# A change to a kernel

A Trainium2 kernel in Tile. Each change is traced through the code before it is run; then its result is given, and at the end why.

## The inputs

From the reference program:

~~~python
kernel_name = 'mk_perceiver_d1_seqx_r2_46bd22'
~~~

The reference program's inputs, by name, type and shape:

~~~text
x: float32 [16, 64, 2048]
ctx_4096: float32 [16, 1601, 2048]
L0_xattn_conv_w: float32 [1, 2, 7]
L0_xattn_bn_gamma: float32 [1]
L0_xattn_bn_beta: float32 [1]
L0_attn_wq: float32 [2048, 2048]
L0_attn_wk: float32 [2048, 512]
L0_attn_wv: float32 [2048, 512]
L0_attn_wo: float32 [2048, 2048]
L0_ffn_gate_w: float32 [8, 2048]
L0_ffn_base_w: float32 [2048, 2048]
L0_ffn_base_b: float32 [2048]
L0_ffn_lora_A: float32 [8, 16, 2048]
L0_ffn_lora_B: float32 [8, 2048, 16]
~~~

## The kernel

This version passes the check below. Lines that stand in the diff are not repeated here, as marked.

~~~python
from contextlib import ExitStack
import numpy as np
import concourse.bass as bass
import concourse.tile as tile
# ... lines 5 to 10 stand in the diff
P = 128
B, S, D = 16, 64, 2048
T = B * S
NC = D // P
# ... lines 15 to 22 stand in the diff
PAD = -3.0e38
C_ID, C_COS, C_SIN, C_MASK, C_SHIFT = 0, 128, 192, 256, 320
N_SHIFT = 390
N_CONST = C_SHIFT + N_SHIFT
def constants():
    c = np.zeros((P, N_CONST), np.float32)
    c[:, C_ID:C_ID + P] = np.eye(P, dtype=np.float32)
    freqs = np.float32(1.0) / np.float32(10000.0) ** (
# ... lines 31 to 44 stand in the diff
    nc = tc.nc
# ... lines 46 to 88 stand in the diff
        nc.scalar.dma_start(out=gsb, in_=gamma.partition_broadcast(P))
        bsb = gp.tile([P, 1], F32, name="bsb")
        nc.scalar.dma_start(out=bsb, in_=beta.partition_broadcast(P))
# ... lines 92 to 98 stand in the diff
                else:
                    nc.vector.scalar_tensor_tensor(
                        band[:, ch, :], shift, w, band[:, ch, :], ALU.mult, ALU.add)
# ... lines 102 to 110 stand in the diff
                    nc.sync.dma_start(out=c[:, :CTX], in_=cT[b, k * P:(k + 1) * P, :])
                    nc.gpsimd.memset(c[:, CTX:], BIG)
                    m8 = tp.tile([P, 4, 8], F32, tag="m8", name=f"m8_{b}_{k}")
                    for r in range(4):
                        nc.vector.max(out=m8[:, r, :], in_=c)
                        nc.vector.match_replace(
                            out=c, in_to_replace=m8[:, r, :], in_values=c, imm_value=GONE)
                    last = tp.tile([P, 72], F32, tag="last", name=f"last_{b}_{k}")
                    nc.scalar.copy(last[:, :S], c[:, :S])
# ... lines 120 to 131 stand in the diff
            v = pooled[:, 1, side, :, :]
            nc.vector.tensor_scalar(v, v, 1.0 / S, S / n, ALU.mult, ALU.mult)
        pz = bank("pz")
        pz4 = pz.rearrange("p (s k b) -> p s k b", s=2, k=NC)
        for ch in range(2):
            nc.tensor.matmul(pz4, band[:, ch, P:2 * P], pooled[:, ch, :, :, :],
                             start=(ch == 0), stop=False)
        for ch in range(2):
            nc.tensor.matmul(pz4[:, :, :NC - 1, :], band[:, ch, :P], pooled[:, ch, :, 1:, :],
# ... lines 141 to 147 stand in the diff
        stat = gp.tile([P, 2, 2], F32, name="stat")
        for what in range(2):
            if what == 0:
                nc.vector.tensor_reduce(part, g2, AX.X, ALU.add)
            else:
                sq = gp.tile([P, 2, NC * B], F32, name="sq")
                for side in range(2):
                    nc.vector.tensor_scalar(
                        g2[:, side, :], g2[:, side, :], stat[:, 0, side:side + 1], None,
                        ALU.subtract)
                nc.vector.tensor_tensor(sq, g2, g2, ALU.mult)
                nc.vector.tensor_reduce(part, sq, AX.X, ALU.add)
            pst = bank(f"pst_{what}")
            nc.tensor.matmul(pst[:, :2], mean_w, part, start=True, stop=True)
            nc.vector.tensor_scalar(stat[:, what, :], pst[:, :2], 1.0 / 16, None, ALU.mult)
        rs = gp.tile([P, 2], F32, name="rs")
        nc.scalar.activation(rs, stat[:, 1, :], AF.Sqrt, bias=eps)
        nc.vector.reciprocal(rs, rs)
        for side in range(2):
            g = g2[:, side, :]
# ... lines 168 to 371 stand in the diff
    import concourse.bacc as bacc
    from concourse.bass_utils import run_bass_kernel_spmd
    a = np.asarray
    ins = {
        "xT": a(x).reshape(T, D).T,
        "cT": a(ctx_4096).transpose(0, 2, 1),
        "cst": constants(),
# ... lines 379 to 388 stand in the diff
        "la": blocks(a(L0_ffn_lora_A).reshape(E * R, D).T)[0],
        "lb": a(L0_ffn_lora_B).transpose(0, 2, 1).reshape(E * R, D),
    }
    nc = bacc.Bacc("TRN2", target_bir_lowering=False, num_devices=1)
    arrays, args = {}, []
    for name, v in ins.items():
        arrays[f"in_{name}_dram"] = v = np.ascontiguousarray(v)
        args.append(nc.dram_tensor(f"in_{name}_dram", v.shape, mybir.dt.from_np(v.dtype),
                                   kind="ExternalInput").ap())
    args.append(nc.dram_tensor("out_0_dram", (D, T), F32, kind="ExternalOutput").ap())
    with tile.TileContext(nc) as tc:
        block_kernel(tc, *args)
    r = run_bass_kernel_spmd(nc, [arrays], core_ids=[0])
    return np.ascontiguousarray(r.results[0]["out_0_dram"].T).reshape(B, S, D)
~~~

## The check

Each version is built for the chip and then run in the instruction-level simulator with its race detector on. The run must end, and the outputs must be finite and agree with the reference within bounds. A version can fail by a data race, a semaphore race, a deadlock, NaN or inf, wrong values, a read of memory that it has not written, or a refusal by the build. The simulator fills memory that was never written with NaN and refuses most reads of bytes that still belong to an earlier tile. Tile gives a tile its slot at its first write; tiles of one tag take their slots in the order in which the code first writes them, while other ready work may be reordered; a deadlock over slots is found when the kernel is built.

## Change 1, to the kernel above

~~~diff
--- before.py
+++ after.py
@@ -5,6 +5,8 @@
 from concourse import mybir
 from concourse._compat import with_exitstack
 F32 = mybir.dt.float32
+F32R = mybir.dt.float32r
+U8 = mybir.dt.uint8
 AF = mybir.ActivationFunctionType
 ALU = mybir.AluOpType
 AX = mybir.AxisListType
@@ -15,8 +17,12 @@
 CTX = 1601
 K_TOP = 38
 HD, NH, NKV = 64, 32, 8
+REPS = NH // NKV
+KP = NKV // 2
 E, R = 8, 16
 HALF = T // 2
+HB = B // 2
+CK = 4
 EPS = 1e-5
 BIG = float(np.finfo(np.float32).max)
 GONE = float(np.finfo(np.float32).min)
@@ -31,14 +37,13 @@
         np.arange(0, HD, 2, dtype=np.float32) / np.float32(HD))
     ang = np.outer(np.arange(S, dtype=np.float32), freqs.astype(np.float32)).astype(np.float32)
     c[:, C_COS:C_COS + S] = np.tile(np.cos(ang).T, (4, 1))
-    c[:, C_SIN:C_SIN + S] = np.tile(np.sin(ang).T, (4, 1))
+    sin = np.sin(ang).T
+    c[:, C_SIN:C_SIN + S] = np.concatenate([-sin, sin, -sin, sin])
     q = np.arange(P)[:, None] % S
     c[:, C_MASK:C_MASK + S] = np.where(np.arange(S)[None, :] > q, np.float32(-1e30), np.float32(0))
     p = np.arange(P)
     c[p, C_SHIFT + p + 131] = 1.0
     return c
-def halves():
-    return [(h, slice(h * HALF, (h + 1) * HALF)) for h in range(2)]
 @with_exitstack
 def block_kernel(ctx: ExitStack, tc: tile.TileContext, xT, cT, cst, cw, gamma, beta,
                  wq, wk, wv, wo, gw, bw, bb, la, lb, outT):
@@ -46,43 +51,31 @@
     PSUM = bass.MemoryType.PSUM
     const = ctx.enter_context(tc.tile_pool(name="const", bufs=1))
     big = ctx.enter_context(tc.tile_pool(name="big", bufs=1))
-    ps = ctx.enter_context(tc.tile_pool(name="ps", bufs=8, space=PSUM))
+    kvp = ctx.enter_context(tc.tile_pool(name="kvp", bufs=1))
+    psj = ctx.enter_context(tc.tile_pool(name="psj", bufs=4, space=PSUM))
+    psa = ctx.enter_context(tc.tile_pool(name="psa", bufs=4, space=PSUM))
     dram = ctx.enter_context(tc.tile_pool(name="dram", bufs=1, space=bass.MemoryType.DRAM))
     def bank(name):
-        return ps.tile([P, 512], F32, tag="ps", name=name)
+        return psa.tile([P, 512], F32, tag="psa", name=name)
+    def jbank(name):
+        return psj.tile([P, 512], F32, tag="psj", name=name)
     mean_w = const.tile([P, P], F32, name="mean_w")
     nc.vector.memset(mean_w, 1.0 / D)
     eps = const.tile([P, 1], F32, name="eps")
     nc.vector.memset(eps, EPS)
-    x1_d = dram.tile([NC, P, T], F32, name="x1_d")
-    def layernorm(pool, dst, src, nm):
-        mean = pool.tile([P, T], F32, tag="ln_mean", name=f"mean_{nm}")
-        rstd = pool.tile([P, T], F32, tag="ln_rstd", name=f"rstd_{nm}")
-        pm = [bank(f"pm_{nm}_{h}") for h, _ in halves()]
-        for k in range(NC):
-            for h, cols in halves():
-                nc.tensor.matmul(pm[h], mean_w, src[:, k, cols], start=(k == 0), stop=(k == NC - 1))
-        for h, cols in halves():
-            nc.scalar.copy(mean[:, cols], pm[h])
-        pv = [bank(f"pv_{nm}_{h}") for h, _ in halves()]
-        for k in range(NC):
-            eng = nc.gpsimd if k % 2 else nc.vector
-            eng.tensor_tensor(dst[:, k, :], src[:, k, :], mean, ALU.subtract)
-            sq = pool.tile([P, T], F32, tag="ln_sq", name=f"sq_{nm}_{k}", bufs=2)
-            nc.scalar.activation(sq, dst[:, k, :], AF.Square)
-            for h, cols in halves():
-                nc.tensor.matmul(pv[h], mean_w, sq[:, cols], start=(k == 0), stop=(k == NC - 1))
-        for h, cols in halves():
-            nc.scalar.activation(rstd[:, cols], pv[h], AF.Sqrt, bias=eps)
-            nc.vector.reciprocal(rstd[:, cols], rstd[:, cols])
-        for k in range(NC):
-            eng = nc.gpsimd if k % 2 else nc.vector
-            eng.tensor_tensor(dst[:, k, :], dst[:, k, :], rstd, ALU.mult)
-    X = big.tile([P, NC, T], F32, tag="A", name="X")
-    F = big.tile([P, NC, T], F32, tag="B", name="F")
+    csb = const.tile([P, C_SHIFT], F32, name="csb")
+    nc.scalar.dma_start(out=csb, in_=cst[:, :C_SHIFT])
+    ident = csb[:, C_ID:C_ID + P]
+    mean0 = const.tile([P, T], F32, name="mean0")
+    std0 = const.tile([P, T], F32, name="std0")
+    rstds = const.tile([P, 2, HALF], F32, name="rstds")
+    gate = const.tile([P, 2, NC, B], F32, name="gate")
+    y_d = [dram.tile([NC, P, HALF], F32, name=f"y_d{h}") for h in range(2)]
+    X = [big.tile([P, NC, HALF], F32, tag=f"half{h}", name=f"X{h}") for h in range(2)]
+    M = kvp.tile([P, 2, NC, HALF], U8, tag="kv", name="M")
     with tc.tile_pool(name="gate", bufs=1) as gp:
-        csb = gp.tile([P, N_CONST], F32, name="csb")
-        nc.scalar.dma_start(out=csb, in_=cst)
+        band_c = gp.tile([P, N_SHIFT], F32, name="band_c")
+        nc.scalar.dma_start(out=band_c, in_=cst[:, C_SHIFT:])
         wsb = gp.tile([P, 14], F32, name="wsb")
         nc.scalar.dma_start(out=wsb, in_=cw.partition_broadcast(P))
         gsb = gp.tile([P, 1], F32, name="gsb")
@@ -92,7 +85,7 @@
         band = gp.tile([P, 2, 3 * P], F32, name="band")
         for ch in range(2):
             for t in range(7):
-                shift = csb[:, C_SHIFT + t:C_SHIFT + t + 3 * P]
+                shift = band_c[:, t:t + 3 * P]
                 w = wsb[:, ch * 7 + t:ch * 7 + t + 1]
                 if t == 0:
                     nc.vector.tensor_scalar(band[:, ch, :], shift, w, None, ALU.mult)
@@ -102,9 +95,30 @@
         pooled = gp.tile([P, 2, 2, NC, B], F32, name="pooled")
         with tc.tile_pool(name="ln1", bufs=1) as lnp, tc.tile_pool(name="top", bufs=2) as tp:
             for k in range(NC):
-                nc.scalar.dma_start(out=X[:, k, :], in_=xT[k * P:(k + 1) * P, :])
-            layernorm(lnp, X, X, "x")
+                for h in range(2):
+                    nc.scalar.dma_start(out=X[h][:, k, :],
+                                        in_=xT[k * P:(k + 1) * P, h * HALF:(h + 1) * HALF])
+            for h in range(2):
+                cols = slice(h * HALF, (h + 1) * HALF)
+                pm = bank(f"pm0_{h}")
+                for k in range(NC):
+                    nc.tensor.matmul(pm, mean_w, X[h][:, k, :], start=(k == 0), stop=(k == NC - 1))
+                nc.scalar.copy(mean0[:, cols], pm)
+                pv = bank(f"pv0_{h}")
+                for k in range(NC):
+                    nc.vector.tensor_tensor(X[h][:, k, :], X[h][:, k, :], mean0[:, cols],
+                                            ALU.subtract)
+                    sq = lnp.tile([P, HALF], F32, tag="sq", name=f"sq0_{h}_{k}", bufs=2)
+                    nc.scalar.activation(sq, X[h][:, k, :], AF.Square)
+                    nc.tensor.matmul(pv, mean_w, sq, start=(k == 0), stop=(k == NC - 1))
+                nc.scalar.activation(std0[:, cols], pv, AF.Sqrt, bias=eps)
+                rstd = lnp.tile([P, HALF], F32, tag="rstd0", name=f"rstd0_{h}")
+                nc.vector.reciprocal(rstd, std0[:, cols])
+                for k in range(NC):
+                    nc.vector.tensor_tensor(X[h][:, k, :], X[h][:, k, :], rstd, ALU.mult)
             for b in range(B):
+                h, b8 = divmod(b, HB)
+                cols = slice(b8 * S, (b8 + 1) * S)
                 sel = tp.tile([P, NC, 72], F32, tag="sel", name=f"sel_{b}")
                 for k in range(NC):
                     c = tp.tile([P, CTX + 2], F32, tag="c", name=f"c_{b}_{k}", bufs=4)
@@ -120,12 +134,14 @@
                     nc.vector.max(out=last[:, S:], in_=c)
                     nc.vector.match_replace(
                         out=sel[:, k, :], in_to_replace=last[:, S:], in_values=last, imm_value=GONE)
-                cols = slice(b * S, (b + 1) * S)
+                Xb = X[h][:, :, cols]
+                nc.vector.tensor_scalar(M[:, h, :, cols], sel[:, :, :S], GONE, None, ALU.is_equal)
+                f = tp.tile([P, NC, S], F32, tag="f", name=f"f_{b}", bufs=1)
                 nc.vector.scalar_tensor_tensor(
-                    F[:, :, cols], sel[:, :, :S], GONE, X[:, :, cols], ALU.is_equal, ALU.mult)
+                    f, sel[:, :, :S], GONE, Xb, ALU.is_equal, ALU.mult)
                 rest = tp.tile([P, NC, S], F32, tag="rest", name=f"rest_{b}", bufs=1)
-                nc.gpsimd.tensor_tensor(rest, X[:, :, cols], F[:, :, cols], ALU.subtract)
-                for side, src in ((0, F[:, :, cols]), (1, rest)):
+                nc.gpsimd.tensor_tensor(rest, Xb, f, ALU.subtract)
+                for side, src in ((0, f), (1, rest)):
                     nc.vector.tensor_reduce(pooled[:, 0, side, :, b], src, AX.X, ALU.max)
                     nc.vector.tensor_reduce(pooled[:, 1, side, :, b], src, AX.X, ALU.add)
         for side, n in ((0, K_TOP), (1, S - K_TOP)):
@@ -141,7 +157,6 @@
                              start=False, stop=False)
             nc.tensor.matmul(pz4[:, :, 1:, :], band[:, ch, 2 * P:], pooled[:, ch, :, :NC - 1, :],
                              start=False, stop=(ch == 1))
-        gate = gp.tile([P, 2, NC, B], F32, name="gate")
         g2 = gate.rearrange("p s k b -> p s (k b)")
         nc.vector.tensor_copy(g2, pz.rearrange("p (s n) -> p s n", s=2))
         part = gp.tile([P, 2], F32, name="part")
@@ -168,204 +183,327 @@
             nc.vector.tensor_scalar(g, g, rs[:, side:side + 1], gsb, ALU.mult, ALU.mult)
             nc.vector.tensor_scalar(g, g, bsb, 0.0, ALU.add, ALU.max)
         nc.scalar.activation(g2, g2, AF.Sigmoid)
-        with tc.tile_pool(name="apply", bufs=2) as ap:
+    nc.vector.tensor_tensor(gate[:, 0], gate[:, 0], gate[:, 1], ALU.subtract)
+    spool = ctx.enter_context(tc.tile_pool(name="spool", bufs=1))
+    wp = ctx.enter_context(tc.tile_pool(name="wp", bufs=3))
+    tp = ctx.enter_context(tc.tile_pool(name="tp", bufs=2))
+    def split(hi, lo, src):
+        nc.scalar.copy(hi, src)
+        nc.vector.tensor_tensor(lo, src, hi.bitcast(F32), ALU.subtract)
+    def weights(src, nm):
+        raw = wp.tile([P, 512], F32, tag="raw", name=f"w_{nm}", bufs=4)
+        nc.sync.dma_start(out=raw, in_=src)
+        hi = wp.tile([P, 512], F32R, tag="hi", name=f"wh_{nm}")
+        lo = wp.tile([P, 512], F32R, tag="lo", name=f"wl_{nm}")
+        split(hi, lo, raw)
+        return hi, lo
+    def product(out, w, x, start, stop):
+        nc.tensor.matmul(out, w[0], x[0], start=start, stop=False)
+        nc.tensor.matmul(out, w[0], x[1], start=False, stop=False)
+        nc.tensor.matmul(out, w[1], x[0], start=False, stop=stop)
+    def operand(h, nm):
+        return tuple(spool.tile([P, NC, HALF], F32R, tag=f"s{i}", name=f"s{i}_{nm}{h}")
+                     for i in range(2))
+    def project(wsrc, xs, nm, last=True):
+        out = jbank(f"pp_{nm}")
+        for c in range(NC // CK):
+            hi, lo = weights(wsrc[:, c * 512:(c + 1) * 512], f"{nm}_{c}")
+            for i in range(CK):
+                k = c * CK + i
+                cols = slice(i * P, (i + 1) * P)
+                product(out, (hi[:, cols], lo[:, cols]), (xs[0][:, k, :], xs[1][:, k, :]),
+                        k == 0, last and k == NC - 1)
+        return out
+    def mixed(h):
+        cols = slice(h * HALF, (h + 1) * HALF)
+        pm, pv = bank(f"pm1_{h}"), bank(f"pv1_{h}")
+        acc = [tp.tile([P, HALF], F32, tag=f"acc{i}", name=f"acc{i}_{h}", bufs=1) for i in range(2)]
+        for k in range(NC):
+            u = tp.tile([P, HALF], F32, tag="ta", name=f"u_{h}_{k}")
+            for b in range(HB):
+                bc = slice(b * S, (b + 1) * S)
+                g1, g0 = (gate[:, s, k, h * HB + b:h * HB + b + 1] for s in range(2))
+                if b < 4:
+                    nc.scalar.activation(u[:, bc], M[:, h, k, bc], AF.Identity, bias=g0, scale=g1)
+                else:
+                    nc.vector.tensor_scalar(u[:, bc], M[:, h, k, bc], g1, g0, ALU.mult, ALU.add)
+            nc.vector.tensor_tensor(u, u, std0[:, cols], ALU.add)
+            x = X[h][:, k, :]
+            nc.vector.tensor_tensor(x, x, u, ALU.mult)
+            sq = tp.tile([P, HALF], F32, tag="tb", name=f"sq1_{h}_{k}")
+            nc.scalar.activation(sq, x, AF.Square)
+            if h == 0:
+                nc.tensor.matmul(pm, mean_w, x, start=(k == 0), stop=(k == NC - 1))
+                nc.tensor.matmul(pv, mean_w, sq, start=(k == 0), stop=(k == NC - 1))
+            elif k == 0:
+                nc.gpsimd.tensor_copy(acc[0], x)
+                nc.gpsimd.tensor_copy(acc[1], sq)
+            else:
+                nc.gpsimd.tensor_tensor(acc[0], acc[0], x, ALU.add)
+                nc.vector.tensor_tensor(acc[1], acc[1], sq, ALU.add)
+        if h:
+            nc.tensor.matmul(pm, mean_w, acc[0], start=True, stop=True)
+            nc.tensor.matmul(pv, mean_w, acc[1], start=True, stop=True)
+        mean, rstd = std0[:, cols], rstds[:, h, :]
+        nc.scalar.copy(mean, pm)
+        t = tp.tile([P, HALF], F32, tag="ta", name=f"m2_{h}")
+        nc.vector.tensor_tensor(t, mean, mean, ALU.mult)
+        nc.vector.tensor_tensor(t, pv, t, ALU.subtract)
+        nc.scalar.activation(t, t, AF.Sqrt, bias=eps)
+        nc.vector.reciprocal(rstd, t)
+        nc.vector.tensor_tensor(mean0[:, cols], mean0[:, cols], mean, ALU.add)
+    def normed(h):
+        for k in range(NC):
+            x = X[h][:, k, :]
+            nc.vector.tensor_tensor(x, x, std0[:, h * HALF:(h + 1) * HALF], ALU.subtract)
+            nc.scalar.dma_start(out=y_d[h][k], in_=x)
+            nc.vector.tensor_tensor(x, x, rstds[:, h, :], ALU.mult)
+    def split_half(src, xs):
+        for k in range(NC):
+            split(xs[0][:, k, :], xs[1][:, k, :], src[:, k, :])
+    def split_heads(Q, xs):
+        for k in range(NC):
+            src = grouped(Q)[:, k // REPS, k % REPS // 2, :, k % 2, :]
+            split(*(v[:, k, :].rearrange("p (b s) -> p b s", s=S) for v in xs), src)
+    cosb, sinb = (csb[:, c:c + S].unsqueeze(1).to_broadcast([P, HB, S]) for c in (C_COS, C_SIN))
+    maskb = csb[:, C_MASK:C_MASK + S].unsqueeze(1).to_broadcast([P, HB, S])
+    def rotated(dst, p, nm):
+        sw = tp.tile([P, HALF], F32, tag="ta", name=f"sw_{nm}")
+        for i in range(4):
+            j = i ^ 1
+            nc.scalar.copy(sw[32 * i:32 * i + 32, :], p[32 * j:32 * j + 32, :])
+        t = tp.tile([P, HALF], F32, tag="tb", name=f"t_{nm}")
+        t, p, sw = (v.rearrange("p (b s) -> p b s", s=S) for v in (t, p, sw))
+        nc.vector.tensor_tensor(t, p, cosb, ALU.mult)
+        nc.gpsimd.tensor_tensor(sw, sw, sinb, ALU.mult)
+        nc.vector.tensor_tensor(dst, t, sw, ALU.add)
+    def keys_values(h, xs, both):
+        KV = kvp.tile([P, 2, 4, HALF], F32, tag="kv", name=f"KV{h}")
+        V, KT = KV[:, 0], KV[:, 1]
+        steps = [(0, 1)] if both else [(0,), (1,)]
+        for step in steps:
+            pk = [jbank(f"pk{h}_{m}") for m in range(4)] if 1 in step else None
+            pv = [(bank if both else jbank)(f"pv{h}_{m}") for m in range(4)] if 0 in step else None
             for k in range(NC):
-                xl = ap.tile([P, T], F32, tag="xl", name=f"xl_{k}", bufs=3)
-                nc.sync.dma_start(out=xl, in_=xT[k * P:(k + 1) * P, :])
-                rest = ap.tile([P, B, S], F32, tag="rest", name=f"rest2_{k}")
-                t = ap.tile([P, B, S], F32, tag="t", name=f"t_{k}")
-                x3 = X[:, k, :].rearrange("p (b c) -> p b c", b=B)
-                f3 = F[:, k, :].rearrange("p (b c) -> p b c", b=B)
-                ga = [gate[:, s, k, :].unsqueeze(2).to_broadcast([P, B, S]) for s in range(2)]
-                nc.gpsimd.tensor_tensor(rest, x3, f3, ALU.subtract)
-                nc.vector.tensor_tensor(t, f3, ga[0], ALU.mult)
-                nc.gpsimd.tensor_tensor(rest, rest, ga[1], ALU.mult)
-                nc.vector.tensor_tensor(t, t, rest, ALU.add)
-                nc.vector.tensor_tensor(x3, t, xl.rearrange("p (b c) -> p b c", b=B), ALU.add)
-                nc.sync.dma_start(out=x1_d[k], in_=X[:, k, :])
-    with tc.tile_pool(name="ln2", bufs=1) as lnp:
-        layernorm(lnp, X, X, "x1")
-    csb = const.tile([P, C_SHIFT], F32, name="csb2")
-    nc.scalar.dma_start(out=csb, in_=cst[:, :C_SHIFT])
-    ident = csb[:, C_ID:C_ID + P]
-    wp = ctx.enter_context(tc.tile_pool(name="wp", bufs=3))
-    def weights(src, nm):
-        w = wp.tile([P, NC, P], F32, tag="w", name=f"w_{nm}")
-        nc.sync.dma_start(out=w, in_=src.rearrange("p (k c) -> p k c", k=NC))
-        return w
-    def project(w, src, nm):
-        out = [bank(f"pp_{nm}_{h}") for h, _ in halves()]
-        for k in range(NC):
-            for h, cols in halves():
-                nc.tensor.matmul(out[h], w[:, k, :], src[:, k, cols],
-                                 start=(k == 0), stop=(k == NC - 1))
-        return out
-    with tc.tile_pool(name="kv", bufs=1) as kvp:
-        V = kvp.tile([P, T // P, NKV * HD], F32, name="V")
-        KT = kvp.tile([P, 4, T], F32, name="KT")
-        QT = big.tile([P, NC * T], F32, tag="B", name="QT")
-        Q7 = QT.rearrange("p (g z y b r s) -> p g z y b r s", g=2, z=2, y=2, b=B, r=2)
-        with tc.tile_pool(name="rope", bufs=2) as rp:
+                x = xs[0][:, k, :], xs[1][:, k, :]
+                first, last = k == 0, k == NC - 1
+                if pk:
+                    w = weights(wk[k], f"k{h}_{k}")
+                    for m in range(4):
+                        cols = slice(m * P, (m + 1) * P)
+                        product(pk[m], [v[:, cols] for v in w], x, first, last)
+                if pv:
+                    w = weights(wv[k], f"v{h}_{k}")
+                    for m in range(4):
+                        cols = slice(m * P, (m + 1) * P)
+                        product(pv[m], [v[:, cols] for v in x], w, first, last)
             for m in range(4):
-                w = weights(wv[m], f"v{m}")
-                for t4 in range(2):
-                    pvv = bank(f"pvv_{m}_{t4}").rearrange("p (t c) -> p t c", t=4)
-                    for t in range(4):
-                        tt = t4 * 4 + t
-                        for k in range(NC):
-                            nc.tensor.matmul(pvv[:, t, :], X[:, k, tt * P:(tt + 1) * P], w[:, k, :],
-                                             start=(k == 0), stop=(k == NC - 1))
-                    nc.scalar.copy(V[:, t4 * 4:t4 * 4 + 4, m * P:(m + 1) * P], pvv)
-            cos, sin = (csb[:, c:c + S].unsqueeze(1).to_broadcast([P, B // 2, S])
-                        for c in (C_COS, C_SIN))
-            def rotated(dst, i, wsrc, nm):
-                w = [weights(wsrc[i + z], f"{nm}{i + z}") for z in range(2)]
-                pr, pi = (project(w[z], X, f"{nm}{i + z}") for z in range(2))
-                for h, cols in halves():
-                    re, im = (v[h].rearrange("p (b s) -> p b s", s=S) for v in (pr, pi))
-                    for z, (a, b, op) in enumerate(((cos, sin, ALU.subtract), (sin, cos, ALU.add))):
-                        ta = rp.tile([P, B // 2, S], F32, tag="ta", name=f"ta_{nm}_{i}_{h}_{z}")
-                        tb = rp.tile([P, B // 2, S], F32, tag="tb", name=f"tb_{nm}_{i}_{h}_{z}")
-                        nc.vector.tensor_tensor(ta, re, a, ALU.mult)
-                        nc.vector.tensor_tensor(tb, im, b, ALU.mult)
-                        nc.gpsimd.tensor_tensor(
-                            dst[z][:, h * (B // 2):(h + 1) * (B // 2), :], ta, tb, op)
-            for i in range(0, 4, 2):
-                rotated([KT[:, i + z, :].rearrange("p (b s) -> p b s", s=S) for z in range(2)],
-                        i, wk, "k")
-            for i in range(0, NC, 2):
-                g, r = divmod(i // 2, 4)
-                rotated([Q7[:, g, z, r // 2, :, r % 2, :] for z in range(2)], i, wq, "q")
-        O = big.tile([P, NC, T], F32, tag="A", name="O")
-        O6 = O.rearrange("p t (h b e s) -> p t h b e s", h=2, e=2, s=S)
-        mask = csb[:, C_MASK:C_MASK + S].unsqueeze(1).to_broadcast([P, B // 2, S])
-        with tc.tile_pool(name="att", bufs=2) as at:
-            for h in range(2):
-                for kv in range(NKV):
-                    g, j = divmod(kv, 4)
-                    rows = slice(32 * j, 32 * j + 32)
-                    for r2 in range(2):
-                        nm = f"{h}_{kv}_{r2}"
-                        psc = bank(f"psc_{nm}").rearrange("p (b s) -> p b s", s=S)
-                        for i in range(B // 2):
-                            b = h * (B // 2) + i
-                            tok = slice(b * S, (b + 1) * S)
-                            for z in range(2):
-                                nc.tensor.matmul(
-                                    psc[:, i, :], Q7[rows, g, z, r2, b].rearrange("p r s -> p (r s)"),
-                                    KT[rows, 2 * g + z, tok], start=(z == 0), stop=(z == 1))
-                        sc = at.tile([P, B // 2, S], F32, tag="sc", name=f"sc_{nm}")
-                        nc.vector.tensor_tensor(sc, psc, mask, ALU.add)
-                        mx = at.tile([P, B // 2], F32, tag="mx", name=f"mx_{nm}")
-                        nc.vector.tensor_reduce(mx, sc, AX.X, ALU.max)
-                        nc.gpsimd.tensor_tensor(
-                            sc, sc, mx.unsqueeze(2).to_broadcast([P, B // 2, S]), ALU.subtract)
-                        nc.scalar.activation(sc, sc, AF.Exp, scale=1.0 / 8)
-                        sm = at.tile([P, B // 2], F32, tag="sm", name=f"sm_{nm}")
-                        nc.vector.tensor_reduce(sm, sc, AX.X, ALU.add)
-                        nc.vector.reciprocal(sm, sm)
-                        nc.gpsimd.tensor_tensor(
-                            sc, sc, sm.unsqueeze(2).to_broadcast([P, B // 2, S]), ALU.mult)
-                        ppt = bank(f"ppt_{nm}").rearrange("p (b n) -> p b n", n=P)
-                        for i in range(4):
-                            nc.tensor.transpose(
-                                ppt[:, i, :], sc[:, 2 * i:2 * i + 2, :].rearrange("p b s -> p (b s)"),
-                                ident)
-                        pt = at.tile([P, 4, P], F32, tag="pt", name=f"pt_{nm}")
-                        nc.scalar.copy(pt, ppt)
-                        for e in range(2):
-                            er = slice(64 * e, 64 * e + 64)
-                            po = bank(f"po_{nm}_{e}")[:, :4 * S].rearrange("p (b s) -> p b s", s=S)
-                            for i in range(4):
-                                for q in range(2):
-                                    nc.tensor.matmul(
-                                        po[64 * q:64 * q + 64, i, :],
-                                        V[er, h * 4 + i, kv * HD:(kv + 1) * HD],
-                                        pt[er, i, q * S:(q + 1) * S], start=True, stop=True)
-                            dst = O6[:, 2 * kv + r2, h, :, e, :]
-                            if e:
-                                nc.scalar.copy(dst, po)
-                            else:
-                                nc.vector.tensor_copy(dst, po)
-    X2 = big.tile([P, NC, T], F32, tag="B", name="X2")
-    with tc.tile_pool(name="oproj", bufs=3) as op:
-        for m in range(NC):
-            w = weights(wo[m], f"o{m}")
-            xl = op.tile([P, T], F32, tag="xl", name=f"x1l_{m}")
-            nc.scalar.dma_start(out=xl, in_=x1_d[m])
-            acc = project(w, O, f"o{m}")
-            for h, cols in halves():
-                nc.vector.tensor_tensor(X2[:, m, cols], acc[h], xl[:, cols], ALU.add)
-    XN = big.tile([P, NC, T], F32, tag="A", name="XN")
-    with tc.tile_pool(name="ln3", bufs=1) as lnp:
-        layernorm(lnp, XN, X2, "x2")
-    with tc.tile_pool(name="ffn", bufs=1) as fp:
-        LB = fp.tile([P, D], F32, name="LB")
-        nc.scalar.dma_start(out=LB, in_=lb)
-        GW = fp.tile([P, NC, E], F32, name="GW")
-        nc.scalar.dma_start(out=GW, in_=gw.rearrange("p (k e) -> p k e", k=NC))
-        BB = fp.tile([P, NC], F32, name="BB")
-        nc.scalar.dma_start(out=BB, in_=bb)
-        NT = T // P
-        pg = bank("pg")[:, :NT * E].rearrange("p (t e) -> p t e", e=E)
+                if pk:
+                    rotated(KT[:, m, :].rearrange("p (b s) -> p b s", s=S), pk[m], f"k{h}_{m}")
+                if pv:
+                    nc.scalar.copy(V[:, m, :], pv[m])
+        return V, KT
+    def grouped(Q):
+        return Q.rearrange("p k t -> p (k t)").rearrange(
+            "p (k y b r s) -> p k y b r s", k=KP, y=2, b=HB, r=2)
+    def queries(h, xs, kp, Q):
+        for r in range(REPS):
+            p = project(wq[kp * REPS + r], xs, f"q{h}_{kp}_{r}")
+            rotated(grouped(Q)[:, kp, r // 2, :, r % 2, :], p, f"q{h}_{kp}_{r}")
+    def attention(h, kp, Q, V, KT):
+        pt = tp.tile([P, 2, 4, 2, P], F32, tag="pt", name=f"pt{h}_{kp}", bufs=1)
+        for e in range(2):
+            er = slice(64 * e, 64 * e + 64)
+            for y in range(2):
+                nm = f"{h}_{kp}_{e}_{y}"
+                psc = bank(f"psc_{nm}").rearrange("p (b s) -> p b s", s=S)
+                for b in range(HB):
+                    tok = slice(b * S, (b + 1) * S)
+                    nc.tensor.matmul(
+                        psc[:, b, :], grouped(Q)[er, kp, y, b].rearrange("p r s -> p (r s)"),
+                        KT[er, kp, tok], start=True, stop=True)
+                sc = tp.tile([P, HB, S], F32, tag="sc", name=f"sc_{nm}")
+                nc.vector.tensor_tensor(sc, psc, maskb, ALU.add)
+                mx = tp.tile([P, HB], F32, tag="mx", name=f"mx_{nm}")
+                nc.vector.tensor_reduce(mx, sc, AX.X, ALU.max)
+                nc.vector.tensor_tensor(
+                    sc, sc, mx.unsqueeze(2).to_broadcast([P, HB, S]), ALU.subtract)
+                nc.scalar.activation(sc, sc, AF.Exp, scale=1.0 / 8)
+                sm = tp.tile([P, HB], F32, tag="sm", name=f"sm_{nm}")
+                nc.vector.tensor_reduce(sm, sc, AX.X, ALU.add)
+                nc.vector.reciprocal(sm, sm)
+                nc.gpsimd.tensor_tensor(
+                    sc, sc, sm.unsqueeze(2).to_broadcast([P, HB, S]), ALU.mult)
+                ppt = bank(f"ppt_{nm}").rearrange("p (b n) -> p b n", n=P)
+                for i in range(4):
+                    nc.tensor.transpose(
+                        ppt[:, i, :], sc[:, 2 * i:2 * i + 2, :].rearrange("p b s -> p (b s)"),
+                        ident)
+                nc.scalar.copy(pt[:, e, :, y, :], ppt)
+        for i in range(4):
+            po = bank(f"po{h}_{kp}_{i}").rearrange("p (b n) -> p b n", b=2)
+            for e in range(2):
+                for b2 in range(2):
+                    br = slice(64 * b2, 64 * b2 + 64)
+                    kv = 2 * kp + e
+                    nc.tensor.matmul(po[64 * e:64 * e + 64, b2, :],
+                                     V[br, i, kv * HD:(kv + 1) * HD], pt[br, e, i, :, :],
+                                     start=True, stop=True)
+            for y in range(2):
+                dst = grouped(Q)[:, kp, y, 2 * i:2 * i + 2]
+                nc.scalar.copy(dst.rearrange("p b r s -> p b (r s)"), po[:, :, y * P:(y + 1) * P])
+    def oproj(h, xs, m, X2):
+        yl = tp.tile([P, HALF], F32, tag="ta", name=f"yl{h}_{m}")
+        nc.scalar.dma_start(out=yl, in_=y_d[h][m])
+        p = project(wo[m], xs, f"o{h}_{m}")
+        nc.vector.tensor_tensor(X2[:, m, :], p, yl, ALU.add)
+    def norm3(h, X2):
+        cols = slice(h * HALF, (h + 1) * HALF)
+        mean, rstd = std0[:, cols], rstds[:, h, :]
+        acc = tp.tile([P, HALF], F32, tag="acc0", name=f"acc3_{h}", bufs=1)
+        for k in range(NC):
+            if k == 0:
+                nc.vector.tensor_copy(acc, X2[:, k, :])
+            else:
+                nc.vector.tensor_tensor(acc, acc, X2[:, k, :], ALU.add)
+        pm = bank(f"pm3_{h}")
+        nc.tensor.matmul(pm, mean_w, acc, start=True, stop=True)
+        nc.scalar.copy(mean, pm)
+        nc.vector.tensor_tensor(mean0[:, cols], mean0[:, cols], mean, ALU.add)
+        acc = tp.tile([P, HALF], F32, tag="acc1", name=f"acc4_{h}", bufs=1)
+        for k in range(NC):
+            x = X2[:, k, :]
+            nc.vector.tensor_tensor(x, x, mean, ALU.subtract)
+            if k == 0:
+                nc.scalar.activation(acc, x, AF.Square)
+            else:
+                sq = tp.tile([P, HALF], F32, tag="tb", name=f"sq3_{h}_{k}")
+                nc.scalar.activation(sq, x, AF.Square)
+                nc.vector.tensor_tensor(acc, acc, sq, ALU.add)
+        pv = bank(f"pv3_{h}")
+        nc.tensor.matmul(pv, mean_w, acc, start=True, stop=True)
+        nc.scalar.activation(rstd, pv, AF.Sqrt, bias=eps)
+        nc.vector.reciprocal(rstd, rstd)
+    def split3(h, X2, xs):
+        for k in range(NC):
+            t = tp.tile([P, HALF], F32, tag="tb", name=f"xn_{h}_{k}")
+            nc.vector.tensor_tensor(t, X2[:, k, :], rstds[:, h, :], ALU.mult)
+            split(xs[0][:, k, :], xs[1][:, k, :], t)
+    BB = const.tile([P, NC], F32, name="BB")
+    nc.scalar.dma_start(out=BB, in_=bb)
+    GW = [const.tile([P, NC * E], F32 if i == 2 else F32R, name=f"GW{i}") for i in range(3)]
+    nc.scalar.dma_start(out=GW[2], in_=gw)
+    split(GW[0], GW[1], GW[2])
+    def experts(h, xs):
+        NT = HALF // P
+        pg = bank(f"pg{h}")
+        for k in range(NC):
+            cols = slice(k * E, (k + 1) * E)
+            product(pg[:E, :], [g[:, cols] for g in GW[:2]], (xs[0][:, k, :], xs[1][:, k, :]),
+                    k == 0, k == NC - 1)
+        lgT = tp.tile([P, HALF], F32, tag="ta", name=f"lgT{h}")
+        nc.scalar.copy(lgT[:E, :], pg[:E, :])
+        pgt = bank(f"pgt{h}")[:, :NT * E].rearrange("p (t e) -> p t e", e=E)
         for t in range(NT):
-            for k in range(NC):
-                nc.tensor.matmul(pg[:, t, :], XN[:, k, t * P:(t + 1) * P], GW[:, k, :],
-                                 start=(k == 0), stop=(k == NC - 1))
-        lg = fp.tile([P, NT, E + 6], F32, name="lg")
+            nc.tensor.transpose(pgt[:, t, :], lgT[:E, t * P:(t + 1) * P], ident[:E, :E])
+        lg = tp.tile([P, NT, E + 6], F32, name=f"lg{h}", tag="lg", bufs=1)
         nc.vector.memset(lg[:, :, E:], PAD)
-        nc.vector.tensor_copy(lg[:, :, :E], pg)
-        m8 = fp.tile([P, NT, 8], F32, name="m8g")
-        two = fp.tile([P, NT, 8], F32, name="two")
+        nc.vector.tensor_copy(lg[:, :, :E], pgt)
+        m8 = tp.tile([P, NT, 8], F32, name=f"m8g{h}", tag="m8g", bufs=1)
+        two = tp.tile([P, NT, 8], F32, name=f"two{h}", tag="two", bufs=1)
         nc.vector.memset(two[:, :, 2:], PAD)
-        sel = fp.tile([P, NT, E + 6], F32, name="selg")
+        sel = tp.tile([P, NT, E + 6], F32, name=f"selg{h}", tag="selg", bufs=1)
         for t in range(NT):
             nc.vector.max(out=m8[:, t, :], in_=lg[:, t, :E])
         nc.vector.tensor_copy(two[:, :, :2], m8[:, :, :2])
         for t in range(NT):
             nc.vector.match_replace(out=sel[:, t, :], in_to_replace=two[:, t, :],
                                     in_values=lg[:, t, :], imm_value=GONE)
-        ex = fp.tile([P, NT, E], F32, name="ex")
+        ex = tp.tile([P, NT, E], F32, name=f"ex{h}", tag="ex", bufs=1)
         nc.vector.tensor_tensor(ex, lg[:, :, :E], m8[:, :, :1].to_broadcast([P, NT, E]),
                                 ALU.subtract)
         nc.scalar.activation(ex, ex, AF.Exp)
         nc.vector.scalar_tensor_tensor(ex, sel[:, :, :E], GONE, ex, ALU.is_equal, ALU.mult)
-        den = fp.tile([P, NT], F32, name="den")
+        den = tp.tile([P, NT], F32, name=f"den{h}", tag="den", bufs=1)
         nc.vector.tensor_reduce(den, ex, AX.X, ALU.add)
         nc.vector.reciprocal(den, den)
         nc.vector.tensor_tensor(ex, ex, den.unsqueeze(2).to_broadcast([P, NT, E]), ALU.mult)
-        wx = fp.tile([P, NT, E, R], F32, name="wx")
+        wx = tp.tile([P, NT, E, R], F32, name=f"wx{h}", tag="ta")
         for t in range(NT):
             nc.vector.tensor_scalar(wx[:, t], ex[:, t].unsqueeze(2).to_broadcast([P, E, R]),
                                     2.0, None, ALU.mult)
-        low = fp.tile([P, T], F32, name="low")
-        pl = project(weights(la, "la"), XN, "la")
-        for h, cols in halves():
-            pw = bank(f"pw_{h}")
-            for i in range(4):
-                nc.tensor.transpose(pw[:, i * P:(i + 1) * P],
-                                    wx[:, h * 4 + i].rearrange("p e r -> p (e r)"), ident)
-            nc.scalar.copy(low[:, cols], pw)
-            nc.vector.tensor_tensor(low[:, cols], low[:, cols], pl[h], ALU.mult)
+        pw = bank(f"pw{h}")
+        for t in range(NT):
+            nc.tensor.transpose(pw[:, t * P:(t + 1) * P],
+                                wx[:, t].rearrange("p e r -> p (e r)"), ident)
+        low = tp.tile([P, HALF], F32, tag="tb", name=f"low{h}")
+        nc.scalar.copy(low, pw)
+        pl = project(la, xs, f"la{h}")
+        nc.vector.tensor_tensor(low, low, pl, ALU.mult)
+        both = tp.tile([P, 2, HALF], F32R, tag="pt", name=f"parts{h}", bufs=1)
+        parts = both[:, 0, :], both[:, 1, :]
+        split(*parts, low)
+        return parts
+    def ffn(h, xs, X2, low):
+        cols = slice(h * HALF, (h + 1) * HALF)
         for m in range(NC):
-            w = weights(bw[m], f"b{m}")
-            acc = [bank(f"pb_{m}_{h}") for h, _ in halves()]
-            for k in range(NC + 1):
-                lhsT = w[:, k, :] if k < NC else LB[:, m * P:(m + 1) * P]
-                for h, cols in halves():
-                    nc.tensor.matmul(acc[h], lhsT, XN[:, k, cols] if k < NC else low[:, cols],
-                                     start=(k == 0), stop=(k == NC))
-            res = fp.tile([P, T], F32, tag="res", name=f"res_{m}", bufs=3)
-            for h, cols in halves():
-                nc.vector.scalar_tensor_tensor(
-                    res[:, cols], acc[h], BB[:, m:m + 1], X2[:, m, cols], ALU.add, ALU.add)
-            nc.scalar.dma_start(out=outT[m * P:(m + 1) * P, :], in_=res)
+            if m % 4 == 0:
+                w = weights(lb[:, m * P:(m + 4) * P], f"lb{h}_{m}")
+            p = project(bw[m], xs, f"b{h}_{m}", last=False)
+            lc = slice(m % 4 * P, (m % 4 + 1) * P)
+            product(p, [v[:, lc] for v in w], low, False, True)
+            res = tp.tile([P, HALF], F32, tag="ta", name=f"res_{h}_{m}")
+            nc.vector.scalar_tensor_tensor(
+                res, p, BB[:, m:m + 1], X2[:, m, :], ALU.add, ALU.add)
+            nc.vector.tensor_tensor(res, res, mean0[:, cols], ALU.add)
+            nc.scalar.dma_start(out=outT[m * P:(m + 1) * P, cols], in_=res)
+    def new_half(h, nm):
+        return big.tile([P, NC, HALF], F32, tag=f"half{h}", name=f"{nm}{h}")
+    mixed(0)
+    normed(0)
+    xs = operand(0, "x")
+    split_half(X[0], xs)
+    V, KT = keys_values(0, xs, True)
+    mixed(1)
+    normed(1)
+    Q0 = new_half(0, "Q")
+    for kp in range(KP):
+        queries(0, xs, kp, Q0)
+        attention(0, kp, Q0, V, KT)
+    xs = operand(1, "x")
+    split_half(X[1], xs)
+    Q1 = new_half(1, "Q")
+    for kp in range(KP):
+        queries(1, xs, kp, Q1)
+    V, KT = keys_values(1, xs, False)
+    xs = operand(0, "o")
+    split_heads(Q0, xs)
+    X2 = [new_half(0, "X2_"), None]
+    for m in range(NC):
+        oproj(0, xs, m, X2[0])
+        if m % 4 == 3:
+            attention(1, m // 4, Q1, V, KT)
+    norm3(0, X2[0])
+    xs = operand(1, "o")
+    split_heads(Q1, xs)
+    X2[1] = new_half(1, "X2_")
+    for m in range(NC):
+        oproj(1, xs, m, X2[1])
+    xs = operand(0, "f")
+    split3(0, X2[0], xs)
+    low = experts(0, xs)
+    norm3(1, X2[1])
+    ffn(0, xs, X2[0], low)
+    xs = operand(1, "f")
+    split3(1, X2[1], xs)
+    low = experts(1, xs)
+    ffn(1, xs, X2[1], low)
 def blocks(w):
     k, m = w.shape
     return w.reshape(k // P, P, m // P, P).transpose(2, 1, 0, 3).reshape(m // P, P, k)
-def rotary_blocks(w, reps):
-    v = w.reshape(NC, P, 2, 4, reps, HD // 2, 2).transpose(2, 4, 6, 1, 0, 3, 5)
-    return v.reshape(4 * reps, P, D)
+def rotary(w, reps):
+    v = w.reshape(D, KP, 2, reps, HD // 2, 2)
+    return v.transpose(0, 1, 3, 2, 5, 4).reshape(D, NKV * reps * HD)
 def kernel(x, ctx_4096, L0_xattn_conv_w, L0_xattn_bn_gamma, L0_xattn_bn_beta, L0_attn_wq,
            L0_attn_wk, L0_attn_wv, L0_attn_wo, L0_ffn_gate_w, L0_ffn_base_w, L0_ffn_base_b,
            L0_ffn_lora_A, L0_ffn_lora_B):
@@ -379,10 +517,11 @@
         "cw": a(L0_xattn_conv_w).reshape(1, 14),
         "gamma": a(L0_xattn_bn_gamma).reshape(1, 1),
         "beta": a(L0_xattn_bn_beta).reshape(1, 1),
-        "wq": rotary_blocks(a(L0_attn_wq), NH // NKV),
-        "wk": rotary_blocks(a(L0_attn_wk), 1),
-        "wv": blocks(a(L0_attn_wv)),
-        "wo": blocks(a(L0_attn_wo)),
+        "wq": blocks(rotary(a(L0_attn_wq), REPS)),
+        "wk": rotary(a(L0_attn_wk), 1).reshape(NC, P, NKV * HD),
+        "wv": a(L0_attn_wv).reshape(NC, P, NKV * HD),
+        "wo": blocks(a(L0_attn_wo).reshape(KP, 2, REPS, HD, D).transpose(0, 2, 1, 3, 4)
+                     .reshape(D, D)),
         "gw": a(L0_ffn_gate_w).reshape(E, NC, P).transpose(2, 1, 0).reshape(P, NC * E),
         "bw": blocks(a(L0_ffn_base_w).T),
         "bb": a(L0_ffn_base_b).reshape(NC, P).T,
~~~

### Trace

1. The diff, hunk by hunk.
- Header: adds `F32R`, `U8`, `REPS`=4, `KP`=4, `HB`=8, `CK`=4.
- Constants: sine rows carry signs for a swapped-halves rotation; `halves` goes.
- Pools: `ps` (8 banks) becomes `psj` (4) and `psa` (4). Adds `kvp` with bufs=1, `csb`, `mean0`, `std0`, `rstds`, `gate` in `const`, DRAM `y_d`, two `X` halves on tags `half0`/`half1`, and `M` (U8) on tag `kv`.
- Gate phase: shifts come from `band_c`; layernorm runs per half; selection fills `M` and a scratch `f`; `gate` moves to `const`.
- Main body: `spool` (s0, s1), `wp`, `tp`; the helpers `split`, `mixed`, `normed`, `keys_values`, `queries`, `attention`, `oproj`, `norm3`, `experts`, `ffn`; and a new driver order.
- Host: `rotary`, and new layouts for wq, wk, wv and wo.

2. SBUF space in the main body, bytes per partition.
- `const`: mean_w 512, eps 32, csb 1280, mean0 4096, std0 4096, rstds 4096, gate 2048, BB 64, GW 3*512=1536; sum 17760.
- `big`: 2*32768=65536. `kvp`: max(16384, 16384)=16384. `spool`: 2*32768=65536.
- `wp`: raw 4*2048, hi 3*2048, lo 3*2048; 20480.
- `tp`: ta 4096, tb 4096, acc0 and acc1 4096, pt 8192, sc 4096, mx and sm 128, and the router tiles 224+128+128+224+128+32=864; 25600.
- Total 211296. The limit is 224 KiB less 16 KiB of scratch, about 208 KiB. It fits by about 1696 bytes.

3. PSUM space. 4 + 4 banks of 2 KiB fill the eight. `keys_values(0, xs, True)` takes four `psj` and four `psa` banks at once, which fits when earlier users of `psa` are released: `pm1_0` and `pv1_0` are last read inside `mixed(0)`. The count closes here.

4. Gate phase. `M[:, h, :, cols]` is written for each b, h = b // 8, so all 16 batches cover both halves before any `mixed`. `f` is `[P, NC, S]`, and `Xb` has the same shape. `band_c[:, t:t + 384]` ends at 390 for t=6, equal to N_SHIFT. Every byte of `M` is written before it is read.

5. Algebra of `mixed`. The normalised X times (std0 + g1*M + g0), with `gate[:, 0]` replaced by g_top minus g_rest, gives (x - mean0) plus the gated term. `mean0` is added back in the final residual, and `mean0 += mean` after each norm keeps that offset. Values agree with the old formula by this reading.

6. Engine rules. `nc.gpsimd` operands are `acc`, `sw`, `rest` and `sc`, all SBUF. `rotated` reads `p` (PSUM) on ScalarE and VectorE only, with one PSUM input each. The partition moves `sw[32i]` from `p[32j]` start on quadrants. The F32R matmuls read tiles written through `split` as F32R outputs; the Trainium skill does not give the builder's rounding rule for that dtype, so a small refusal risk remains.

7. Rotation of tag `kv`, bufs=1. The tiles are `M`, `KV0`, `KV1`. Question: is `M` finished when `KV0` must be written? The driver reads:
`V, KT = keys_values(0, xs, True)`
`mixed(1)`
`mixed(1)` reads `M[:, h, k, bc]` with h=1 for k = 0..15 and b = 0..7. So `M` is released only after all 128 of those reads. The first writes of `KV0` are `nc.vector.tensor_tensor(dst, t, sw, ALU.add)` into `KT` and `nc.scalar.copy(V[:, m, :], pv[m])`. Both need the single slot that `M` holds. By itself this only delays them, since ready work may be moved ahead, so whether `mixed(1)` can move ahead decides the matter.

8. What the reads of `M` need. Each k of `mixed(1)` starts with `u = tp.tile(..., tag="ta", ...)`, and the M reads write `u`. Tag `ta` has bufs=2. Tiles of `ta` in code order near here: `u_0_14`, `u_0_15`, `m2_0`, then `sw_k0_0`, `sw_k0_1`, `sw_k0_2`, `sw_k0_3`, then `u_1_0`.
- Trip m=0: `nc.scalar.copy(sw[...], p[...])` needs only `pk[0]`, so `sw_k0_0` takes one slot. Its last reader is the add into `dst`, which is `KT`, blocked on the `kv` slot.
- Trip m=1: `sw_k0_1` takes the other slot, and its last reader is blocked in the same way.
- Trip m=2: `sw_k0_2` needs a `ta` slot, and neither is released.
- `u_1_0` stands behind `sw_k0_2` and `sw_k0_3` in the tag and cannot get a slot.
The cycle is: `KV0` waits for the release of `M`; `M` waits for the reads that write `u_1_*`; `u_1_0` waits for a `ta` slot; both slots wait for the add into `KV0`. No schedule breaks it.

9. A second cycle through `psa`? `pv0_0..3` hold all four `psa` banks until the copies into `V`, which also wait for `M`. `pm1_1` and `pv1_1` are written only after the accumulations when h=1, so the M reads themselves do not need those banks. The bank claim adds nothing; the `tb` tag (`t_k0_0`, `t_k0_1` held, `sq1_1_*` behind) tightens the same knot.

10. Other tag rotations. `half0`: X0's last reads are in `split_half(X[0], xs)`, traced before `Q0`; `split_heads(Q0, xs)` comes before `X2_0`. `half1`: X1 is split before `Q1`, and `split_heads(Q1, xs)` precedes `X2_1`. `s0`/`s1`: each operand's last projection precedes the next `split` in code. `KV1` follows `attention(0, ...)`. These have no backward read.

11. Weighing. Space fits narrowly, and values and operand engines show no fault. The cycle of step 8 is present on every schedule and would be found while slots are assigned, before any instruction runs. The doubt left from step 6 is a refusal over an F32R operand, which nothing printed supports. The forecast is a slot deadlock between `M`, `KV0` and tag `ta`.

Verdict before the run: it deadlocks (chance of passing: 6 in 100).

### Result

The version deadlocked.

~~~text
DeadlockException: Deadlock detected!
Tile lg1_14580 (needed by I-14581, InstMemset from kernel.py::410) is waiting for a slot of tag 'lg' of pool 'tp' (bufs=1); all of that tag's slots are held by lg0_12953.
Tile two1_14584 (needed by I-14585, InstMemset from kernel.py::414) is waiting for a slot of tag 'two' of pool 'tp' (bufs=1); all of that tag's slots are held by two0_12957.
Tile KV0_4998 (needed by I-5591, InstTensorTensor from kernel.py::279) is waiting for a slot of tag 'kv' of pool 'kvp' (bufs=1); all of that tag's slots are held by M_86.
Tile sw_k0_2_5603 (needed by I-5604, InstTensorCopy from kernel.py::274) is waiting for a slot of tag 'ta' of pool 'tp' (bufs=2); all of that tag's slots are held by sw_k0_0_5583, sw_k0_1_5593.
Tile pp_q0_0_2_6089 (needed by I-6096, InstMatmult from kernel.py::201) is waiting for a slot of tag 'psj' of pool 'psj' (bufs=4); all of that tag's slots are held by pk0_2_5001, pk0_3_5002, pp_q0_0_0_5925, pp_q0_0_1_6007.
Tile wh_q0_0_2_3_6146 (needed by I-6148, InstTensorCopy from kernel.py::191) is waiting for a slot of tag 'hi' of pool 'wp' (bufs=3); all of that tag's slots are held by wh_q0_0_2_0_6092, wh_q0_0_2_1_6110, wh_q0_0_2_2_6128.
Tile w_q0_0_3_3_6226 (needed by I-6227, InstDMACopy from kernel.py::195) is waiting for a slot of tag 'raw' of pool 'wp' (bufs=4); all of that tag's slots are held by w_q0_0_2_3_6144, w_q0_0_3_0_6172, w_q0_0_3_1_6190, w_q0_0_3_2_6208.
If the tiles on a line above must be live at the same time, raise bufs= for their tag or give some of them another tag.
  line 538, in kernel: with tile.TileContext(nc) as tc:
~~~

## Trying a fix

Steps 7 and 8 found it: `KV0_4998` waits on `M_86` in tag `kv` (bufs=1), while `sw_k0_2_5603` finds `sw_k0_0_5583` and `sw_k0_1_5593` holding `ta`. `mixed(1)` must precede `keys_values(0, xs, True)`; a separate slot for `M` would exceed the 1696 spare bytes.

~~~diff
--- before.py
+++ after.py
@@ -464,6 +464,6 @@
     xs = operand(0, "x")
     split_half(X[0], xs)
+    mixed(1)
     V, KT = keys_values(0, xs, True)
-    mixed(1)
     normed(1)
     Q0 = new_half(0, "Q")
~~~

Every read of `M` and every `u_1_*` tile now precedes the `sw_k0_*` tiles, so `M` can be released without `KV0`. `pm1_1` and `pv1_1` are finished before `pv0_0..3` take the four `psa` banks. No space is added. In program order the live tiles of `ta`, `tb`, `hi` and `psj` fit their counts. The remaining risk is a numeric, F32R or race fault that the deadlock hid. Chance of passing: 80 in 100.

The patched version failed with a data race.

~~~text
PsumBankConflict: PSUM bank conflict (core 0): PE WRITE(po0_0_0_6354) and the earlier PE WRITE(po0_0_0_6354) both use PSUM bank 6, partitions 0-31, and nothing orders them: the earlier instruction is PE instruction #827 and engine PE is only synchronized with PE instructions through #810. PSUM collision: two Tensor Engine matmuls from different row tiles (stationary operands at SBUF partitions 0 and 64, tiling mode 64x64) write the same PSUM bank quadrant (partitions 0-63 and 0-63) without ordering. The PE array runs different row tiles of one tiling mode concurrently; on trn2 this is NRT error 1004 (PSUM_COLLISION) at 4 or more fp32 columns per matmul and silently wrong sums at 1-2 columns. Order the two with a semaphore wait, or put them on different banks. (neuron-cc's scheduler fences such pairs, in a pass concourse does not run; Tile serializes the accesses to each PSUM bank.)
[cut]
~~~

### A second try, on top of the first

The slot deadlock is gone; the run now shows a fault that it hid. Both writes named are to `po0_0_0_6354`, in bank 6, with stationary operands at SBUF partitions 0 and 64. In `attention`, the added loop `for b2 in range(2)` takes `V[br, i, ...]` with `br` starting at 64 * b2, and both row tiles write the same partitions of one `po`, in different columns. Disjoint columns do not help, since a collision goes by bank and quadrant, as the Trainium skill's PSUM page states. The old code kept one bank per row half. The repair must give each `b2` its own bank; `e` may share it, since it moves only the output partitions. The `psc` banks already differ by `e`, and the `pgt` transposes all start at partition 0, so neither repeats the slip.

~~~diff
--- before.py
+++ after.py
@@ -342,15 +342,15 @@
                 nc.scalar.copy(pt[:, e, :, y, :], ppt)
         for i in range(4):
-            po = bank(f"po{h}_{kp}_{i}").rearrange("p (b n) -> p b n", b=2)
-            for e in range(2):
-                for b2 in range(2):
-                    br = slice(64 * b2, 64 * b2 + 64)
+            for b2 in range(2):
+                po = bank(f"po{h}_{kp}_{i}_{b2}")[:, :2 * P]
+                br = slice(64 * b2, 64 * b2 + 64)
+                for e in range(2):
                     kv = 2 * kp + e
-                    nc.tensor.matmul(po[64 * e:64 * e + 64, b2, :],
+                    nc.tensor.matmul(po[64 * e:64 * e + 64, :],
                                      V[br, i, kv * HD:(kv + 1) * HD], pt[br, e, i, :, :],
                                      start=True, stop=True)
-            for y in range(2):
-                dst = grouped(Q)[:, kp, y, 2 * i:2 * i + 2]
-                nc.scalar.copy(dst.rearrange("p b r s -> p b (r s)"), po[:, :, y * P:(y + 1) * P])
+                for y in range(2):
+                    dst = grouped(Q)[:, kp, y, 2 * i + b2]
+                    nc.scalar.copy(dst.rearrange("p r s -> p (r s)"), po[:, y * P:(y + 1) * P])
     def oproj(h, xs, m, X2):
         yl = tp.tile([P, HALF], F32, tag="ta", name=f"yl{h}_{m}")
~~~

Each `po` bank now receives writes from a single row tile, and its two matmuls write different partitions. It is reused only after both copies have read it. Eight `po` tiles per call rotate through the four `psa` banks, each finished before the next in program order, so no slot cycle arises. Each destination keeps its b, r, s place. What remains is a fault after the first attention call that no run has reached, such as a numeric difference. Chance of passing: 79 in 100.

The patched version passed the check.

The runs confirm both repairs in turn: the first try built and met the bank collision, and the last passed; it was not run on a chip. It cures both faults. It gives up the place of `mixed(1)` after `keys_values` and the copies that took two batches at once: eight `po` tiles per `attention` call, where the change had four. In the first try, "1696 spare bytes" should be about 1,500, still less than a second slot needs. Its "must precede" is too strong: giving `u` a tag in which it does not queue behind the `sw_k0_*` tiles would also break that cycle. The second try's "must give each `b2` its own bank" is too strong as well, since the message also allows a semaphore wait between the two matmuls.

## Why change 1 failed

Tiles of one tag are first written in code order, and a slot is released only after the last use of its tile. A reader that could move ahead is therefore still bound by the tags of what it writes. Before the change there was no `M`: the gated sum was formed in the `apply` pool, before `V` and `KT` were written, and those two had slots of their own.

The second fault has another rule: matmuls from different row tiles of one tiling mode may run at once, so their outputs need different banks, or a wait or an explicit drain between them, in any shared quadrant. Slots are counted per tile and do not separate two writes into one tile. The old loop took `po` anew for each `e`, and `e` chose the rows there. The change made `b2` choose the rows but kept one `po` for both values.

On a chip. The build stops while the instructions are being ordered, so no program exists and nothing reaches a chip.

The trace in hindsight. Steps 7 and 8 decided the result.
Step 2 is false at "25600": the listed `tp` sizes add to 25568 (24576 + 128 + 864). Hence "211296" should be 211264, and "1696" should be about 1,500, the limit being about 212,800.
Step 6 is false at "`nc.gpsimd` operands are `acc`, `sw`, `rest` and `sc`": `c`, `f`, `Xb`, `x`, `sq`, `sinb` and `sm` are also operands, all SBUF. The patched version keeps the `split` and `product` lines and the same pools, and its pass settles the F32R refusal doubt and the fit in space.
Step 9 rightly gave the `psa` banks no part in the cycle. Its remark that tag `tb` "tightens the same knot" is false: the reads of `M` write `u`, and each `u` is released by the multiply into `x`, so neither waits for a `sq1_1_*` tile.
Steps 3 and 6 counted banks and checked operands but did not ask which row tiles write one bank, so the collision in `po` went unseen. Step 10's rotations raised no further deadlock.

To carry over. When a new tile reuses a bufs=1 tag whose old tile still has readers later in the code, list every slot those readers need. If they queue in a tag behind tiles that use up its slots and whose release depends on writing the new tile, the build deadlocks even though the readers could otherwise move ahead. When a loop over stationary row halves is reordered, check again that halves which write the same quadrant use different PSUM banks or have a wait or an explicit drain between them.
